# A change to a kernel

A Trainium2 kernel in raw Bass. Each change is traced through the code before it is run; then its result is given, and at the end why.

## The inputs

The reference program's inputs, by name, type and shape:

~~~text
x: float32 [4, 256, 128]
ctx_1024: float32 [4, 256, 128]
fside_1xSxS2_0: float32 [1, 256, 256]
fside_SxS2_0: float32 [256, 256]
mask_Bx1xSxS2_ik1: int32 [4, 1, 256, 256]
mask_BxS2_bk0: bool [4, 256]
g_xattn: float32 [4]
g_ffn: float32 [4]
L0_xattn_adj: float32 [256, 256]
L0_xattn_Wq: float32 [128, 128]
L0_xattn_bq: float32 [128]
L0_xattn_Wk: float32 [128, 128]
L0_xattn_bk: float32 [128]
L0_xattn_Wv: float32 [128, 128]
L0_xattn_bv: float32 [128]
L0_xattn_Wo: float32 [128, 128]
L0_xattn_bo: float32 [128]
L0_ffn_weight: float32 [128, 128]
L0_ffn_bias: float32 [128]
L1_xattn_in_proj_w: float32 [384, 128]
L1_xattn_in_proj_b: float32 [384]
L1_xattn_out_proj_w: float32 [128, 128]
L1_xattn_out_proj_b: float32 [128]
L1_ffn_w_r1: float32 [128, 32]
L1_ffn_b_r1: float32 [32]
L1_ffn_w_r2: float32 [32, 8]
L1_ffn_b_r2: float32 [8]
L1_ffn_w_h1: float32 [128, 32]
L1_ffn_b_h1: float32 [32]
L1_ffn_w_h2: float32 [32, 1]
L1_ffn_b_h2: float32 [1]
L1_ffn_expert_w1: float32 [8, 256, 64]
L1_ffn_expert_b1: float32 [8, 64]
L1_ffn_expert_w2: float32 [8, 64, 384]
L1_ffn_expert_b2: float32 [8, 384]
L1_ffn_w_s1: float32 [256, 64]
L1_ffn_b_s1: float32 [64]
L1_ffn_w_s2: float32 [64, 384]
L1_ffn_b_s2: float32 [384]
L1_ffn_shared_weight: float32 []
L1_ffn_w_f1: float32 [128, 256]
L1_ffn_b_f1: float32 [256]
L1_ffn_w_f2: float32 [256, 128]
L1_ffn_b_f2: float32 [128]
L1_ffn_integration_weight: float32 [128]
L1_ffn_mu: float32 [128]
L2_xattn_Wq: float32 [128, 128]
L2_xattn_bq: float32 [128]
L2_xattn_Wk: float32 [128, 128]
L2_xattn_bk: float32 [128]
L2_xattn_Wv: float32 [128, 128]
L2_xattn_bv: float32 [128]
L2_xattn_Wo: float32 [128, 128]
L2_xattn_bo: float32 [128]
L2_ffn_w_gate: int32 [384, 128]
L2_ffn_w_up: int32 [384, 128]
L2_ffn_w_down: int32 [128, 384]
L3_xattn_Wq: float32 [128, 512]
L3_xattn_Wkv: float32 [128, 1024]
L3_xattn_Wout: float32 [512, 128]
L3_xattn_gm: float32 [128]
L3_xattn_bm: float32 [128]
L3_xattn_gl: float32 [128]
L3_xattn_bl: float32 [128]
L3_ffn_w_gate: float32 [128, 8]
L3_ffn_c_fc: float32 [8, 128, 384]
L3_ffn_c_proj: float32 [8, 192, 128]
~~~

## The kernel

This version passes the check below. Parts that the changes do not touch are left out, as marked.

~~~python
from contextlib import ExitStack
import concourse.bass as bass
from concourse import mybir
P = 128
B, S, D = 4, 256, 128
TOK = B * S
NT = TOK // P
TPB = S // P
NC = TOK // 512
H16, DH = 16, 8
PAD = 32
HG = P // PAD
NG = H16 // HG
PW = NG * P
VW = H16 * DH + PAD - DH
# ... lines 16 to 27 left out
LG = 16
UNITS = 64
# ... lines 30 to 63 left out
    put("we1v", NE * HID1 + HID1)
    put("we2", (NE // 2 + 1) * 3 * D)
    put("be2", (NE + 1) * 3)
    put("wf1", 2 * D)
    put("wf2", 2 * D)
    put("wq3", IN3)
    put("wk3", IN3)
    put("wv3", IN3)
    put("wo3", 4 * D)
    put("wg", NE)
    put("wfc", NE * FF3)
    put("wpj", NE * 2 * D)
    return table, at
COL, NCOL = columns()
EDGES = [0, COL["wk1"][0], COL["wr1"][0], COL["wq3"][0], COL["wg"][0], NCOL]
CI, _at = {}, 0
for _n, _w in [("bk0", 1), ("bk1", 1), ("bk2", 1), ("bq0", 1), ("bq1", 1), ("bq2", 1),
               ("bv0", 4), ("bv1", 4), ("bv2", 4), ("br1", 1),
               ("bh1", 1), ("bh2", 1), ("be1", 5), ("bf1", 2), ("bf2", 1), ("iw", 1), ("mu", 1),
               ("sw", 1), ("gm", 1), ("bm", 1), ("gl", 1), ("bl", 1)]:
    CI[_n] = (_at, _w)
    _at += _w
LAG, PV_T, OTR_T, SEL_T, OUT_T = 3, 8, 9, 13, 27
PT_SLOTS = 7
LATER = [(S, 2 * S), (2 * S, 4 * S)]
REST = TOK - S
HE_AT, HE_N = [0, 9, 15], [9, 6, 6]
# ... lines 91 to 97 stand in the diff
UN = (NE,) + tuple(range(NE))
SP_SLOTS = 13
PAIR1 = ((4,), (0, 6), (0, 2), ())
PAIR2 = ((0, 4, 6), (4,), (0, 4), (2, 6))
ADDS1 = ((0, 1, 2, 3, 4, 6, 7), (2, 3, 0, 4, 5, 6), (0, 2, 4, 5, 6, 7), (0, 1, 2, 3, 4, 5, 6, 7))
ADDS2 = ((0, 2, 3, 4, 6), (0, 1, 2, 3, 4, 6, 7), (0, 2, 3, 4, 6, 7), (0, 1, 2, 4, 5, 6))
def nth(e):
    return UN.index(e) + 1
def program(nc, x_in, ctx_in, ctxT_in, w_in, adj_in, mask_in, pad_in, wint_in, out):
    with ExitStack() as stack:
        def sb(name, shape, dt=F32):
            return stack.enter_context(nc.sbuf_tensor(name, shape, dt))
        def sem(name):
            return stack.enter_context(nc.semaphore(name))
        bank = [stack.enter_context(nc.psum_tensor(f"bank{i}", [P, 512], F32)) for i in range(8)]
        W = sb("W", [P, NCOL])
        X = sb("X", [P, NT, D])
        XN = sb("XN", [P, NT, D])
        XT = sb("XT", [P, TOK])
        CT = sb("CT", [P, TOK])
        ADJ = sb("ADJ", [P, 3, TPB, S])
        PADW = sb("PADW", [P, B * S // 4], I32)
        PADM = PADW[:, :].bitcast(U8).rearrange("p (b k) -> p b k", b=B)
        ADJM = sb("ADJM", [P, B, TPB, S])
        WINT = sb("WINT", [P, 3, HID2], I32)
        ARENA = sb("ARENA", [P, 20480])
        RING = sb("RING", [P, 14, 512])
        small = sb("small", [P, 848])
        NMX = sb("NMX", [P, 2 * UNITS])
        SUMS = sb("SUMS", [P, 2 * UNITS])
        def w(name, a=0, b=None, rows=P, row0=0):
            at, width = COL[name]
            return W[row0:row0 + rows, at + a:at + (width if b is None else b)]
        def col(name, i=0, rows=P):
            at = COL["cols"][0] + CI[name][0] + i
            return W[0:rows, at:at + 1]
        ident = w("ident")
        MASK = ARENA[:, 12288:14336].bitcast(I32).rearrange("p (b q k) -> p b q k", b=B, q=TPB)
        ROWS = w("expert_row").bitcast(BF16)
        GATE = small[:, 0:8]
# ... lines 138 to 143 stand in the diff
        RSTD = small[:, 96:104]
        VE = small[:, 104:112]
        HALF = small[:, 112:120]
        AMAX = small[:, 120:122]
        AMAXR = small[:, 122:124]
        SCL = small[:, 124:126]
        UNS = small[:, 128:129]
        SWC = small[:, 130:131]
        SWI = small[:, 131:132]
        LOG = small[:, 140:204].rearrange("p (t e) -> p t e", t=NT)
        EXPL = small[:, 204:268].rearrange("p (t e) -> p t e", t=NT)
        SEL = small[:, 268:332].rearrange("p (t e) -> p t e", t=NT)
        SELB = small[:, 332:396].rearrange("p (t e) -> p t e", t=NT)
        WT8 = small[:, 396:460].rearrange("p (t e) -> p t e", t=NT)
        DEN = small[:, 468:476]
        RDEN = small[:, 476:484]
        RDEN3 = RDEN.rearrange("p (t o) -> p t o", o=1)
        NML = small[:, 484:492].rearrange("p (t o) -> p t o", o=1)
        IDXF = small[:, 492:508].rearrange("p (t k) -> p t k", t=NT)
        IWH = small[:, 536:537]
        BH2H = small[:, 535:536]
        QS = ARENA[:, 0:8192].bitcast(BF16).rearrange("p (h t) -> p h t", h=H16)
        KS = ARENA[:, 8192:12288].bitcast(BF16).rearrange("p (j t) -> p j t", j=H16 // 2)
        V = ARENA[:, 14336:14336 + NT * VW].rearrange("p (t f) -> p t f", t=NT)
        KFS = [ARENA[:, 15616:15616 + REST], ARENA[:, 15616:15616 + REST], ARENA[:, 12288:12288 + REST]]
        QF = ARENA[:, 16384:16384 + REST]
        KP = ARENA[:, 17152:18304].bitcast(BF16).rearrange("p (w t) -> p w t", w=3)
        QP = ARENA[:, 18304:19456].bitcast(BF16).rearrange("p (w t) -> p w t", w=3)
        Q32 = ARENA[:, 0:8192].rearrange("p (h t) -> p h t", h=H16)
        K32 = ARENA[:, 8192:12288].rearrange("p (j t) -> p j t", j=H16 // 2)
        BOR = small[3 * PAD:P, 720:848]
        ONE_AT = 3 * PAD + DH
        QT3 = ARENA[:, 0:4096].rearrange("p (g t) -> p g t", g=4)
        KT3 = ARENA[:, 4096:12288].rearrange("p (g b k) -> p g b k", g=4, b=B)
        V3 = ARENA[:, 12288:20480].rearrange("p (b t f) -> p b t f", b=B, t=4)
# ... lines 179 to 194 left out
        WBF = small[:, 540:572].bitcast(BF16).rearrange("p (t e) -> p t e", t=NT)
        BE2H = small[:, 508:535]
# ... lines 197 to 211 left out
        def SBANK(n):
            return bank[(0, 1, 7)[n % 3]]
# ... lines 214 to 233 left out
        MX2 = small[:, 460:468].rearrange("p (t o) -> p t o", o=1)
        s_ld = [sem(f"s_ld{i}") for i in range(len(EDGES) - 1)]
        s_ldx = sem("s_ldx")
        s_ldc = sem("s_ldc")
        s_ldcx = sem("s_ldcx")
        s_ldm = sem("s_ldm")
        s_ldw = sem("s_ldw")
        s_out = sem("s_out")
        s_dve = sem("s_dve")
        s_pool = sem("s_pool")
        s_set = sem("s_set")
        s_gate = sem("s_gate")
        s_var = sem("s_var")
        s_rstd = sem("s_rstd")
        s_xn = sem("s_xn")
        s_fa, s_ea = sem("s_fa"), sem("s_ea")
        s_fb, s_eb = sem("s_fb"), sem("s_eb")
        s_fd, s_ed = sem("s_fd"), sem("s_ed")
        s_adjm = sem("s_adjm")
        s_fk, s_ek = sem("s_fk"), sem("s_ek")
        s_kp = sem("s_kp")
        s_bk, s_bkq = sem("s_bk"), sem("s_bkq")
        s_hf, s_he = sem("s_hf"), sem("s_he")
        s_ldm2, s_ldm3 = sem("s_ldm2"), sem("s_ldm3")
        s_qp = sem("s_qp")
        s_kw, s_ks, s_kr = sem("s_kw"), sem("s_ks"), sem("s_kr")
        s_qw = [sem(f"s_qw{k}") for k in range(len(LATER))]
# ... lines 261 to 267 stand in the diff
        s_t = sem("s_t")
        s_te, s_to = sem("s_te"), sem("s_to")
        s_x = sem("s_x")
        s_am, s_amr = sem("s_am"), sem("s_amr")
        s_q8 = sem("s_q8")
        s_log = sem("s_log")
        s_far = sem("s_far")
        s_el = sem("s_el")
        s_wt = sem("s_wt")
        s_sel = sem("s_sel")
        s_f6 = sem("s_f6")
        s_h = [sem(f"s_h{p}") for p in range(4)]
        s_sp = [sem(f"s_sp{p}") for p in range(4)]
        s_gt = [sem(f"s_gt{p}") for p in range(4)]
        s_at = {p: sem(f"s_at{p}") for p in (2, 3)}
        s_rf = [sem(f"s_rf{p}") for p in range(4)]
        s_hl = [sem(f"s_hl{p}") for p in range(4)]
        s_tt = {p: sem(f"s_tt{p}") for p in (2, 3)}
        s_t1 = [sem(f"s_t1{p}") for p in range(4)]
        s_t2 = [sem(f"s_t2{p}") for p in range(4)]
        s_p1 = [sem(f"s_p1{p}") for p in range(4)]
        s_p2 = [sem(f"s_p2{p}") for p in range(4)]
        s_a1 = [sem(f"s_a1{p}") for p in range(4)]
        s_a2 = [sem(f"s_a2{p}") for p in range(4)]
        s_pad = sem("s_pad")
        s_nerr = sem("s_nerr")
        s_xnext = sem("s_xnext")
        s_int = sem("s_int")
# ... lines 296 to 307 left out
        scratch = [nc.dram_tensor(f"scratch{i}", (H16 * 6 * DH, TOK), BF16, kind="Internal").ap() for i in range(6)]
# ... lines 309 to 363 left out
        def half(c):
            return slice(c * 512, (c + 1) * 512)
        @block.sync
        def _(sp):
            sp.dma_start(CT[:, :], ctxT_in).then_inc(s_ldc, 16)
            sp.dma_start(W[:, 0:EDGES[1]], w_in[:, 0:EDGES[1]]).then_inc(s_ld[0], 16)
            sp.dma_start(X[:, :, :], x_in).then_inc(s_ldx, 16)
            sp.dma_start(ADJ[:, 0, :, :], adj_in[:, 0, :, :]).then_inc(s_ldm, 16)
            sp.dma_start(MASK[:, 0, :, :], mask_in[:, 0, :, :]).then_inc(s_ldm, 16)
            sp.dma_start(MASK[:, 1:B, :, :], mask_in[:, 1:B, :, :]).then_inc(s_ldm2, 16)
            sp.dma_start(PADW[:, :], pad_in).then_inc(s_ldm2, 16)
            def write(side, parts, slots, t0, t1, ready, n_ready, written):
                rows = scratch[side].rearrange("(h i d) t -> i h d t", h=H16, i=6)
                for part in range(3):
                    sp.wait_ge(ready, n_ready + part + 1)
                    for i in slots[part]:
                        sp.dma_start(rows[i][:, :, t0:t1], parts[:, part, t0 - S:t1 - S]).then_inc(written, 16)
            def read(side, dst, t0, t1, written, n_written, done):
                sp.wait_ge(written, n_written)
                rows = scratch[side].rearrange("(j e r) t -> e r j t", e=2, r=6 * DH)
                for e in range(2):
                    sp.dma_start(dst(e)[:, :, t0:t1], rows[e][:, :, t0:t1]).then_inc(done, 16)
            def write_keys(a):
                write(a, KP, ((0, 1, 2), (3, 4), (5,)), S, TOK, s_kp, 3 * a, s_kw)
            def read_keys(a):
                read(a, lambda e: KS[64 * e:64 * e + 48, :, :], S, 2 * S, s_kw, 96 * (a + 1), s_ks)
            def queries(a):
                for k, (t0, t1) in enumerate(LATER):
                    write(3 + a, QP, ((0, 3, 5), (1, 4), (2,)), t0, t1, s_qp, 3 * (len(LATER) * a + k), s_qw[k])
                    read(3 + a, lambda e: QS[64 * e:64 * e + 48, e::2, :], t0, t1, s_qw[k], 96 * (a + 1), s_qs[k])
# ... lines 394 to 400 stand in the diff
            for i in range(1, 5):
                sp.dma_start(W[:, EDGES[i]:EDGES[i + 1]], w_in[:, EDGES[i]:EDGES[i + 1]]).then_inc(s_ld[i], 16)
            sp.dma_start(WINT[:, :, :], wint_in).then_inc(s_ldw, 16)
            write_keys(1)
            sp.wait_ge(s_s, UNITS)
# ... lines 406 to 412 stand in the diff
            sp.dma_start(CX, ctx_in).then_inc(s_ldcx, 16)
            for c in range(NC):
                sp.wait_ge(s_x, c + 1)
                sp.dma_start(out[:, 4 * c:4 * c + 4, :], X[:, 4 * c:4 * c + 4, :]).then_inc(s_out, 16)
            sp.wait_ge(s_out, 16 * NC)
        @block.gpsimd
        def _(pool):
            n_link, n_ln = [0], [0]
            def link(ins):
                n_link[0] += 1
                ins.then_inc(s_pool, 1)
                pool.wait_ge(s_pool, n_link[0])
            def root(a=0, b=NT):
                n_ln[0] += 1
                pool.wait_ge(s_var, n_ln[0])
                nc.gpsimd.tensor_tensor(RSTD[:, a:b], VE[:, a:b], HALF[:, a:b], ALU.pow).then_inc(s_rstd, 1)
            def roots():
                root(0, TPB)
                root(TPB, NT)
            def masks(a, b0, b1):
                if a > 0:
                    pool.wait_ge(s_ldm3, 16)
                if a == 2:
                    pool.wait_ge(s_set, 3)
                for b in range(b0, b1):
                    if a == 0:
                        pool.wait_ge(s_set, 3 + b)
                    else:
                        pool.wait_ge(s_max, 2 * UNITS * (a - 1) + 32 * (b + 1))
                    for q in range(TPB):
                        if a == 0:
                            i = b * TPB + q
                            link(nc.gpsimd.tensor_scalar(ADJM[:, b, q, :], ADJM[:, b, q, :], NANQ[:, i:i + 1], None,
                                                         ALU.add))
                        elif a == 2:
                            link(nc.gpsimd.tensor_scalar(ADJM[:, b, q, :], PADM[:, b, :], -BIG, NANB[:, b:b + 1],
                                                         ALU.mult, ALU.add))
                        else:
# ... lines 451 to 463 stand in the diff
                    pool.wait_ge(done, n + 1)
                    link(nc.gpsimd.tensor_tensor(src, src, parts[:, 0, :], ALU.subtract))
                if second:
                    nc.gpsimd.tensor_copy(parts[:, 1, :], src).then_inc(done, 1)
                    pool.wait_ge(done, n + 2)
                    nc.gpsimd.tensor_tensor(parts[:, 2, :], src, parts[:, 1, :], ALU.subtract).then_inc(done, 1)
            def key_parts(a, first=True, second=True):
                pool.wait_ge(s_ek, (6, 10, 12)[a])
                pool.wait_ge(s_kw, 96 * a)
                three_parts(KFS[a], KP, s_kp, 3 * a, first, second)
            def query_parts(a):
                for k, (t0, t1) in enumerate(LATER):
                    pool.wait_ge(s_he, HE_AT[a] + 3 + k)
# ... lines 477 to 484 stand in the diff
            pool.wait_ge(s_adjm, TPB)
# ... lines 486 to 496 stand in the diff
            nc.gpsimd.partition_all_reduce(AMAXR[:, 0:1], AMAX[:, 0:1], P,
                                           bass.bass_isa.ReduceOp.max).then_inc(s_amr, 1)
            roots()
            pool.wait_ge(s_xn, 3 * NT)
            key_parts(1)
# ... lines 502 to 508 stand in the diff
            pool.wait_ge(s_kp, 9)
            nc.gpsimd.memset(RH[32:33, :], 1.0).then_inc(s_pad, 1)
            pool.wait_ge(s_pad, 1)
            masks(2, 3, B)
            def add1(p, e):
                h, k = half(p % NC), ADDS1[p].index(e)
                acc = VEL if p < NC else BACC
                if e in PAIR1[p]:
                    pool.wait_ge(s_p1[p], PAIR1[p].index(e) + 1)
                else:
                    pool.wait_ge(s_t1[p], nth(e))
                if k >= 1:
                    pool.wait_ge(s_a1[p], k)
                nc.gpsimd.tensor_tensor(acc[:, h], SP_OF(p, NE) if k == 0 else acc[:, h], SP_OF(p, e),
                                        ALU.add).then_inc(s_a1[p], 1)
            def add2(p, e):
                h, k = half(p % NC), ADDS2[p].index(e)
                if e in PAIR2[p]:
                    pool.wait_ge(s_p2[p], PAIR2[p].index(e) + 1)
                else:
                    pool.wait_ge(s_t2[p], nth(e))
                if k >= 1:
                    pool.wait_ge(s_a2[p], k)
                nc.gpsimd.tensor_tensor(GACC[:, h], AT_OF(NE) if k == 0 else GACC[:, h], AT_OF(e),
                                        ALU.add).then_inc(s_a2[p], 1)
            add1(0, 0)
# ... lines 535 to 554 left out
            add2(1, 4)
            add2(1, 6)
            add1(1, 6)
            add2(1, 7)
            add1(2, 0)
            add2(2, 0)
            add2(2, 2)
            add2(2, 3)
            add1(2, 2)
            add1(2, 4)
            add1(2, 5)
            add2(2, 4)
            add2(2, 6)
            add2(2, 7)
            add2(3, 0)
            add2(3, 1)
            add1(2, 6)
            add1(2, 7)
            add1(3, 0)
            add1(3, 1)
            add2(3, 2)
            add2(3, 4)
            add2(3, 5)
            add1(3, 2)
            add1(3, 3)
            add1(3, 4)
            add1(3, 5)
# ... lines 582 to 596 stand in the diff
            root(0, FAST)
            root(FAST, NT)
            for _ in range(3):
                root()
            root(0, FAST)
            root(FAST, NT)
        @block.scalar
        def _(act):
            ra, rb, rk, rd, rh = rings()
            def empty_xt(cuts=[(0, 512), (512, 1024)]):
                for a, b in cuts:
                    nc.scalar.activation(XT[:, a:b], ra.take(act)[:, 0:b - a], ACT.Copy).then_inc(s_ea, 1)
            def keys(a):
                for t0, t1 in KEY_CUTS:
                    nc.scalar.activation(KFS[a][:, t0 - S:t1 - S], rk.take(act)[:, 0:t1 - t0], ACT.Identity,
                                         bias=col(f"bk{a}")).then_inc(s_ek, 1)
            def first_keys(a, g0, g1):
                for g in range(g0, g1):
                    nc.scalar.activation(K32[:, 2 * g:2 * g + 2, 0:P],
                                         rk.take(act)[:, 0:S].rearrange("p (k c) -> p k c", k=2), ACT.Identity,
                                         bias=BKQ[:, g, a:a + 1]).then_inc(s_ek, 1)
            def first_queries(a, g0, g1, ring, done):
                for g in range(g0, g1):
                    nc.scalar.activation(Q32[:, 2 * g:2 * g + 2, 0:P],
                                         ring.take(act)[:, 0:S].rearrange("p (k c) -> p k c", k=2), ACT.Identity,
                                         bias=BKQ[:, g, 3 + a:4 + a], scale=float(DH) ** -0.5).then_inc(done, 1)
            def later_xt():
                for t0, t1 in LATER:
                    nc.scalar.activation(XT[:, t0:t1], rh.take(act)[:, 0:t1 - t0], ACT.Copy).then_inc(s_he, 1)
            def later_queries(a):
                for t0, t1 in LATER:
                    nc.scalar.activation(QF[:, t0 - S:t1 - S], rh.take(act)[:, 0:t1 - t0], ACT.Identity,
                                         bias=BQS[:, a:a + 1], scale=float(DH) ** -0.5).then_inc(s_he, 1)
# ... lines 630 to 638 left out
            def latents():
                for G in range(LG + 2):
                    if G < LG:
                        for j in range(4):
# ... lines 643 to 646 left out
                            nc.scalar.activation(LP_OF(u), bank[j][:, :], ACT.Exp, bias=NMX[:, u:u + 1],
                                                 accum_out=SUMS[:, u:u + 1]).then_inc(l_exp, 1)
# ... lines 649 to 654 left out
                    if 1 <= G < LG + 1:
# ... lines 656 to 664 left out
            def attention(a):
                three = a == 3
                base = UNITS * a
# ... lines 668 to 709 left out
                for t in range(UNITS + OTR_T):
                    if t < UNITS:
                        n = base + t
# ... lines 713 to 720 left out
                        act.wait_ge(s_max, 2 * n + 2)
                        if n >= 4:
                            act.wait_ge(s_t, n - 3)
                        for q in range(2):
                            nc.scalar.activation(P_OF(n)[:, q * S:(q + 1) * S], S_OF(n)[:, q, :], ACT.Exp,
                                                 bias=NMX[:, 2 * t + q:2 * t + q + 1], scale=-1.0,
                                                 accum_out=SUMS[:, 2 * t + q:2 * t + q + 1]
                                                 ).then_inc(s_exp, 1)
                    u = t - LAG
                    if 0 <= u < UNITS and u % 4 == 2:
                        n = base + u
# ... lines 732 to 735 left out
                    if t >= OTR_T and (t - OTR_T) % 4 == 0 and (t - OTR_T) // 4 < UNITS // 4:
                        g = (t - OTR_T) // 4
                        G = base // 4 + g
# ... lines 739 to 856 left out
            act.wait_ge(s_int, 2 * NC)
# ... lines 858 to 885 left out
        def _(pe):
# ... lines 887 to 895 left out
            def turn(src, t0=0, t1=NT, ring=ra, full=s_fa):
                for t in range(t0, t1):
                    if (t - t0) % 4 == 0:
                        bk = ring.fill(pe)
                    pe.wait_ge(s_xn, NT * n_xn[0] + t + 1)
# ... lines 901 to 909 left out
            def biases():
                at = COL["cols"][0] + CI["bk0"][0]
                for h in range(H16):
                    g, j = h // HG, h % HG
                    mm = nc.tensor.matmul(bank[5][PAD * j:PAD * j + PAD, 6 * g:6 * g + 6],
                                          w("ident", DH * h, DH * h + PAD), W[:, at:at + 6], start=True, stop=True)
                mm.then_inc(s_bk, 1)
            def heads(out, name, g, rhs):
                for j in range(HG):
                    f = DH * (HG * g + j)
# ... lines 920 to 925 left out
            def first_keys(a, g0, g1):
                for g in range(g0, g1):
                    heads(rk.fill(pe)[:, 0:S], f"wk{a}", g, CT[:, 0:S]).then_inc(s_fk, 1)
            def first_queries(a, g0, g1, ring, full):
                for g in range(g0, g1):
# ... lines 931 to 950 left out
            def latents():
                for G in range(LG + 2):
                    if G < LG:
# ... lines 954 to 960 left out
                    if G >= 2:
# ... lines 962 to 975 left out
                        for j in range(4):
                            r, q = 64 * (j % 2), S + j // 2 * P
                            mm = nc.tensor.matmul(bank[7][r:r + 64, q:q + P],
                                                  SUMS[:, 4 * H + j:4 * H + j + 1].to_broadcast([P, 64]),
                                                  ident, start=True, stop=True)
                        mm.then_inc(l_pv, 1)
                    if 1 <= G < LG + 1:
# ... lines 983 to 993 left out
                    if G == LG + 1:
# ... lines 995 to 1003 left out
            def attention(a):
                three = a == 3
                base = UNITS * a
# ... lines 1007 to 1039 left out
                for t in range(UNITS + SEL_T):
                    if t < UNITS:
                        n = base + t
                        b, j, g = t // 16, t % 4, t // 4 % 4
                        h = 4 * g + j
                    if t < UNITS and b == 0 and t % 2 == 0:
                        if j == 0 and g < 2:
                            pe.wait_ge(s_ek, rk.n - 1 + g)
                        elif j == 0:
                            pe.wait_ge(s_he, HE_AT[a] + HE_N[a] - 3 + g)
                        if n >= 2:
                            pe.wait_ge(s_max, 2 * n - 2)
                        for q in range(2):
                            for i in range(2):
                                r = slice(PAD * (j + i), PAD * (j + i) + DH)
                                mm = nc.tensor.matmul(
                                    SBANK(n + i)[:, q * S:(q + 1) * S].rearrange("p (k c) -> p k c", k=2),
                                    Q32[r, 2 * g + q, 0:P], K32[r, 2 * g:2 * g + 2, 0:P], start=True, stop=True)
                                if q == 1:
                                    mm.then_inc(s_s, 1)
                    if t == 1:
                        for t0, t1 in LATER:
                            turn(XN, t0 // P, t1 // P, rh, s_hf)
                    if t == 3:
                        later_queries(a)
                    if t == 4 and a == 0:
                        values(0, 0, NC, rh, s_hf)
                    if t == 4 and a == 0:
# ... lines 1068 to 1076 stand in the diff
                            pe.wait_ge(s_kr, 32 * (a + 1))
# ... lines 1078 to 1087 stand in the diff
                        if u == 0:
                            pe.wait_ge(s_ek, rk.n)
                        pe.wait_ge(s_exp, 2 * n + 2)
                        if n >= 3:
                            m = n - 3
                            if m % 4 == 2:
                                pe.wait_ge(s_te, m // 4 + 1)
                            else:
                                pe.wait_ge(s_to, m // 4 * 3 + min(m % 4 + 1, 3))
                        bk = TBANK(n)
                        for kt in range(2):
                            for q in range(2):
                                o = kt * S + q * P
                                i = q * S + kt * P
                                mm = nc.tensor.transpose(bk[:, o:o + P], P_OF(n)[:, i:i + P], ident)
                        mm.then_inc(s_t, 1)
                    k = t - PV_T
                    if k >= 0 and k % 4 <= 1 and k // 4 < UNITS // 4:
                        G, part = k // 4, k % 4
                        GG = base // 4 + G
                        b, g = G // 4, G % 4
                        if part == 0:
                            pe.wait_ge(s_te, GG + 1)
                            pe.wait_ge(s_to, 3 * GG + 3)
                            if G == 0:
                                pe.wait_ge(s_he, rh.n)
                                pe.wait_ge(s_zero, 1 if a < 2 else 2)
                            pv = la.fill(pe)
                        for j in range(4):
                            f = DH * (4 * g + j)
                            mm = nc.tensor.matmul(pv[PAD * j:PAD * j + PAD, 0:S],
                                                  V[:, 2 * b + part, f:f + PAD],
                                                  PT_OF(base + 4 * G + j)[:, part * S:(part + 1) * S],
                                                  start=(part == 0), stop=(part == 1))
                        if part == 1:
                            mm.then_inc(s_fa, 1)
                            otr_at[G] = ra.n + la.n
                    for G in range(UNITS // 4):
                        if t != sel_t(G):
                            continue
                        if G == LG - 1:
                            pe.wait_ge(s_max, 2 * (base + UNITS))
                            bk = bank[1]
                            lb.n += 1
# ... lines 1132 to 1138 stand in the diff
                            mm = nc.tensor.matmul(bk[PAD * h:PAD * h + PAD, qt * P:(qt + 1) * P],
                                                  SUMS[:, i:i + 1].to_broadcast([P, PAD]),
                                                  ident, start=True, stop=True)
                        mm.then_inc(s_fb, 1)
                    if t >= OUT_T and (t - OUT_T) % 16 < TPB and (t - OUT_T) // 16 < B - 1:
                        q = (t - OUT_T) % 16
                        if q == 0:
                            pe.wait_ge(s_eb, rb.n + lb.n)
                            if t == OUT_T:
                                pe.wait_ge(s_wo, a + 1)
                            ob = lb.fill(pe)
                        for g in range(4):
                            mm = nc.tensor.matmul(ob[:, q * D:(q + 1) * D], OTN[:, g, q * P:(q + 1) * P],
                                                  w(f"wo{a}", g * P, (g + 1) * P), start=(g == 0), stop=(g == 3))
                        if q == TPB - 1:
                            mm.then_inc(s_fb, 1)
                    if t == UNITS + PV_T - 2:
                        pe.wait_ge(s_eb, rb.n + lb.n - 1)
                        for q in range(TPB):
                            o = bank[(0, 7)[q]][:, 0:D]
                            for g in range(3):
                                nc.tensor.matmul(o, OTNL[:, g, q * P:(q + 1) * P],
                                                 w(f"wo{a}", g * P, (g + 1) * P), start=(g == 0), stop=False)
                        pe.wait_ge(s_eb, rb.n + lb.n)
                        for q in range(TPB):
                            mm = nc.tensor.matmul(bank[(0, 7)[q]][:, 0:D], OTNL[:, 3, q * P:(q + 1) * P],
                                                  w(f"wo{a}", 3 * P, 4 * P), start=False, stop=True)
# ... lines 1166 to 1171 left out
                pe.wait_ge(s_max, 2 * (base + UNITS))
# ... lines 1173 to 1222 left out
            def hidden(p, js):
                it, c = divmod(p, NC)
                if it == 1:
                    pe.wait_ge(s_int, c + 1)
# ... lines 1227 to 1248 left out
            def refine(p):
                pe.wait_ge(s_xnext, p + 1)
# ... lines 1251 to 1341 left out
            for c in range(NC):
# ... lines 1343 to 1346 left out
                pe.wait_ge(s_int, NC + c + 1)
# ... lines 1348 to 1403 left out
                nc.tensor.matmul(bk[:, 0:NT * NE], w("before"), chosen, start=True, stop=False)
# ... lines 1405 to 1438 left out
            pe.wait_ge(l_x, 2 * B)
# ... lines 1440 to 1460 left out
        def _(dve):
# ... lines 1462 to 1468 left out
            def link(ins):
                chain(ins)
                settle()
# ... lines 1472 to 1479 left out
            def normalise(src, dst, a, b, last=True):
                n_ln[0] += 1
                dve.wait_ge(s_rstd, n_ln[0])
                for t in range(a, b):
                    ins = nc.vector.tensor_scalar(dst[:, t, :], src[:, t, :], MV[:, t, 0:1], RSTD[:, t:t + 1],
                                                  ALU.subtract, ALU.mult)
                    if last:
                        ins.then_inc(s_xn, 1)
# ... lines 1488 to 1499 left out
            def mask_terms(b0, b1, done):
                n = slice(TPB * b0, TPB * b1)
# ... lines 1502 to 1522 left out
            def latents():
                for G in range(LG + 2):
                    if G < LG:
# ... lines 1526 to 1531 left out
                    for j in (0, 2):
                        if 0 <= E < LG:
# ... lines 1534 to 1547 left out
                    if G < LG:
                        dve.wait_ge(l_exp, 4 * G + 4)
                        nc.vector.reciprocal(SUMS[:, 4 * G:4 * G + 4], SUMS[:, 4 * G:4 * G + 4]).then_inc(l_rs, 1)
                    if G == LG - 2:
                        dve.wait_ge(l_x, FAST)
                        statistics(X, 0, FAST)
                    if G == LG:
# ... lines 1555 to 1560 left out
                dve.wait_ge(l_x, 2 * B)
# ... lines 1562 to 1564 left out
            def attention(a):
                three = a == 3
                base = UNITS * a
# ... lines 1568 to 1578 left out
                    latents()
                    return
                la, lb = loop_rings(ra, rb)
                for t in range(UNITS + SEL_T):
                    if t < UNITS:
                        n = base + t
                        b = t // 16
                        if a == 0 and t == 3:
                            pad_terms()
                        if a == 0 and t == W8_T:
                            nc.vector.tensor_reduce(AMAX[:, 1:2], w("w8"), AX.X, ALU.max,
                                                    apply_absolute_value=True).then_inc(s_am, 1)
                        if a == 0 and t in MASK_T:
                            more_masks(MASK_T[t])
                        dve.wait_ge(s_adjm, (a * B + b + 1) * TPB)
                        if n >= 3:
                            dve.wait_ge(s_exp, 2 * n - 4)
                        dve.wait_ge(s_s, n + 1)
                        for q in range(2):
                            nc.vector.tensor_tensor_reduce(
                                out=S_OF(n)[:, q, :], in0=SBANK(n)[:, q * S:(q + 1) * S],
                                in1=ADJM[:, b, q, :], scale=-1.0, scalar=BIG, op0=ALU.add, op1=ALU.min,
                                accum_out=NMX[:, 2 * t + q:2 * t + q + 1]).then_inc(s_max, 1)
                    u = t - LAG
                    if 0 <= u < UNITS and u % 4 != 2:
                        n = base + u
                        dve.wait_ge(s_t, n + 1)
# ... lines 1606 to 1612 stand in the diff
                    for G in range(UNITS // 4):
                        if t != sel_t(G):
                            continue
                        GG = base // 4 + G
                        if G == LG - 1:
                            statistics(X, 0, FAST)
                        src = lb.take(dve)
                        dst = OTN
                        if G >= LG - 4:
                            dst = OTNL
                        if G == LG - 1:
                            src = bank[1]
                            dve.wait_ge(s_ea, PV_AT[a] + LG)
                        nc.vector.tensor_tensor(dst[:, G % 4, :], OTR[:, GG % 2, :], src[:, 0:S],
                                                ALU.mult).then_inc(s_eb, 1)
                    if t == WO_T:
                        if a == 0:
                            dve.wait_ge(s_he, HE_AT[0] + HE_N[0] - 2)
                        else:
                            dve.wait_ge(s_ea, PV_AT[a] - 1)
                        rows = w(f"wo{a}", 3 * P, 4 * P, rows=PAD, row0=3 * PAD)
                        nc.vector.scalar_tensor_tensor(rows, BOR, w("ident", ONE_AT, ONE_AT + 1, rows=PAD,
                                                                    row0=3 * PAD), rows, ALU.mult,
                                                       ALU.add).then_inc(s_wo, 1)
                    if t > OUT_T and (t - OUT_T) % 16 == TPB - 1 and (t - OUT_T) // 16 < B - 1:
                        b = (t - OUT_T) // 16
                        src = lb.take(dve)
# ... lines 1640 to 1643 left out
                    if t == UNITS + PV_T - 2:
# ... lines 1645 to 1684 left out
            nc.vector.tensor_scalar(BQS, W[:, at:at + 3], float(DH) ** -0.5, None, ALU.mult).then_inc(s_bkq, 1)
# ... lines 1686 to 1688 left out
            nc.vector.tensor_scalar(BKQ[:, :, 3:6], src[:, :, 3:6], float(DH) ** -0.5, None,
# ... lines 1690 to 1693 left out
            dve.wait_ge(s_xn, n_xn[0])
# ... lines 1695 to 1758 left out
            def first(p, es):
                for e in es:
                    sp = SP_OF(p, e)
                    if e < NE:
                        wgt = rw.take(dve)
                        dve.wait_ge(s_sp[p], nth(e))
                        nc.vector.tensor_tensor(sp, sp, wgt[:, :], ALU.mult).then_inc(s_t1[p], 1)
                    else:
                        dve.wait_ge(s_sp[p], nth(e))
                        nc.vector.tensor_scalar(sp, sp, SWC, None, ALU.mult).then_inc(s_t1[p], 1)
# ... lines 1769 to 1809 left out
            def x_next(p):
# ... lines 1811 to 1823 left out
                nc.vector.scalar_tensor_tensor(GACC[:, h], GACC[:, h], DT / 2, cur[:, h],
                                               ALU.mult, ALU.add).then_inc(s_xnext, 1)
            def integrate(p):
# ... lines 1827 to 1829 left out
                dve.wait_ge(s_xnext, p + 1)
# ... lines 1831 to 1833 left out
                nc.vector.scalar_tensor_tensor(INT1[:, h], NERR[:, h], IWH, cur[:, h], ALU.mult,
                                               ALU.add).then_inc(s_int, 1)
                if it == 0:
                    dve.wait_ge(s_int, p + 1)
# ... lines 1838 to 1976 left out
            def weighted(e):
                if e >= 3:
                    dve.wait_ge(s_pj, e - 2)
                for c in range(NC):
                    wgt = rb.take(dve)
                    r = slice(F2 * c, F2 * c + F2)
# ... lines 1983 to 2003 left out
def counts():
    group = UNITS // 4
# ... lines 2006 to 2017 left out
_att = UNITS // 4 + B
RB_AT = [0, _att + NC, 2 * _att + NC + 1 + 2 * NC, 3 * _att + NC + 1 + 2 * NC + NT]
OUT_AT = [[RB_AT[a] + g + 1 + len([b for b in range(B) if OUT_T + 16 * b < SEL_T + 4 * g]) for g in range(16)]
# ... lines 2021 to 2025 left out
def pack(inputs):
# ... lines 2027 to 2052 left out
    def spread(a):
        a = a.reshape(H16, DH, -1)
        out = np.zeros((H16, PAD, a.shape[2]), np.float32)
        out[:, 0:DH] = a
        return out.reshape(H16 * PAD, -1)
    for a, (wq, bq, wk, bk, wv, bv, wo, bo) in enumerate(att):
# ... lines 2059 to 2111 left out
def kernel(**inputs):
# ... lines 2113 to 2120 left out
    words = np.ascontiguousarray(get("mask_BxS2_bk0")).reshape(1, B * S).view(np.int32)
    pad = np.ascontiguousarray(np.broadcast_to(words, (P, B * S // 4)))
    wint = np.stack([get("L2_ffn_w_gate").T, get("L2_ffn_w_up").T,
                     get("L2_ffn_w_down").T.reshape(3, P, D).transpose(1, 0, 2).reshape(P, HID2)], axis=1)
    arrays = {
# ... lines 2126 to 2130 left out
        "mask": np.ascontiguousarray(get("mask_Bx1xSxS2_ik1").reshape(B, TPB, P, S).transpose(2, 0, 1, 3)),
# ... lines 2132 to 2141 left out
    return np.ascontiguousarray(y.transpose(1, 0, 2)).reshape(B, S, D)
~~~

## The check

Each version is built for the chip and then run in the instruction-level simulator with its race detector on. The run must end, and the outputs must be finite and agree with the reference within bounds. A version can fail by a data race, a semaphore race, a deadlock, NaN or inf, wrong values, a read of memory that it has not written, or a refusal by the build. The simulator fills memory that was never written with NaN and refuses most reads of bytes that still belong to an earlier tile.

## Change 1, to the kernel above

~~~diff
--- before.py
+++ after.py
@@ -91,7 +91,8 @@
 WO_T = 12
 MASK_T = {5: 1, 20: 2, 36: 3}
 FAST = 6
-W8_T = 24
+W8_T = 8
+EARLY_G = 4
 def sel_t(g):
     return SEL_T + 4 * g if g < LG - 2 else UNITS + LAG
 KEY_CUTS = [(S, S + 512), (S + 512, TOK)]
@@ -138,6 +139,7 @@
         BQS = small[:, 8:11]
         BKQ = small[:, 576:600].rearrange("p (g i) -> p g i", g=4)
         WARM = small[:, 600:601]
+        MINUS = small[:, 608:616]
         NANQ, NANB = small[:, 20:28], small[:, 28:32]
         STAT = small[:, 32:80].rearrange("p (t s) -> p t s", t=NT)
         MV = small[:, 80:96].rearrange("p (t s) -> p t s", t=NT)
@@ -261,7 +263,7 @@
         s_qs = [sem(f"s_qs{k}") for k in range(len(LATER))]
         s_zero = sem("s_zero")
         s_wo = sem("s_wo")
-        s_rs = sem("s_rs")
+        s_rs, s_rp = sem("s_rs"), sem("s_rp")
         s_s = sem("s_s")
         s_max = sem("s_max")
         s_exp = sem("s_exp")
@@ -394,7 +396,6 @@
                     if k == 0:
                         read(a, lambda e: KS[64 * e:64 * e + 48, :, :], 2 * S, TOK, s_kw, 96 * (a + 1), s_kr)
             write_keys(0)
-            sp.wait_ge(s_zero, 1)
             read_keys(0)
             queries(0)
             sp.dma_start(ADJ[:, 1:3, :, :], adj_in[:, 1:3, :, :]).then_inc(s_ldm3, 16)
@@ -406,7 +407,7 @@
             read_keys(1)
             queries(1)
             write_keys(2)
-            sp.wait_ge(s_zero, 2)
+            sp.wait_ge(s_int, 2 * NC)
             read_keys(2)
             queries(2)
             sp.wait_ge(s_fa, PV_AT[2] + UNITS // 4)
@@ -451,13 +452,14 @@
                             link(nc.gpsimd.tensor_scalar(ADJM[:, b, q, :], PADM[:, b, :], -BIG, None, ALU.mult))
                         nc.gpsimd.tensor_tensor(ADJM[:, b, q, :], ADJM[:, b, q, :], ADJ[:, a, q, :],
                                                 ALU.add).then_inc(s_adjm, 1)
-            def clear_queries(h0, h1):
-                link(nc.gpsimd.memset(Q32[:, h0:h1, P:4 * P], 0.0))
-            def clear_keys():
-                link(nc.gpsimd.memset(K32[:, :, P:4 * P], 0.0))
             def clear_pads():
                 link(nc.gpsimd.memset(V[:, :, D:VW], 0.0))
                 nc.gpsimd.memset(V[:, :, D:D + 1], 1.0).then_inc(s_zero, 1)
+            def reciprocals(a, g0, g1):
+                for G in range(g0, g1):
+                    pool.wait_ge(s_exp, 2 * (UNITS * a + 4 * G + 4))
+                    nc.gpsimd.tensor_tensor(SUMS[:, 8 * G:8 * G + 8], SUMS[:, 8 * G:8 * G + 8], MINUS,
+                                            ALU.pow).then_inc(s_rp, 1)
             def three_parts(src, parts, done, n, first=True, second=True):
                 if first:
                     nc.gpsimd.tensor_copy(parts[:, 0, :], src).then_inc(done, 1)
@@ -477,8 +479,7 @@
                     pool.wait_ge(s_qw[k], 96 * a)
                     cut = slice(t0 - S, t1 - S)
                     three_parts(QF[:, cut], QP[:, :, cut], s_qp, 3 * (len(LATER) * a + k))
-            clear_queries(0, H16)
-            clear_keys()
+            link(nc.gpsimd.memset(MINUS, -1.0))
             clear_pads()
             pool.wait_ge(s_set, 1)
             roots()
@@ -486,11 +487,20 @@
             pool.wait_ge(s_xn, NT)
             key_parts(0)
             query_parts(0)
-            masks(0, 1, B)
+            masks(0, 1, 2)
             pool.wait_ge(s_am, 1)
             nc.gpsimd.partition_all_reduce(AMAXR[:, 1:2], AMAX[:, 1:2], P,
                                            bass.bass_isa.ReduceOp.max).then_inc(s_amr, 1)
-            masks(1, 0, 3)
+            masks(0, 2, 3)
+            reciprocals(0, EARLY_G, 9)
+            masks(0, 3, B)
+            reciprocals(0, 9, 10)
+            masks(1, 0, 1)
+            reciprocals(0, 10, 12)
+            masks(1, 1, 2)
+            reciprocals(0, 12, 14)
+            masks(1, 2, 3)
+            reciprocals(0, 14, LG)
             root(0, FAST)
             root(FAST, NT)
             pool.wait_ge(s_am, 2)
@@ -502,7 +512,13 @@
             query_parts(1)
             masks(1, 3, B)
             key_parts(2)
-            masks(2, 0, 3)
+            reciprocals(1, EARLY_G, 8)
+            masks(2, 0, 1)
+            reciprocals(1, 8, 12)
+            masks(2, 1, 2)
+            reciprocals(1, 12, 14)
+            masks(2, 2, 3)
+            reciprocals(1, 14, LG)
             root(0, FAST)
             root(FAST, NT)
             pool.wait_ge(s_ea, XT_AT[2])
@@ -582,15 +598,11 @@
             add1(3, 6)
             add1(3, 7)
             add2(3, 6)
-            pool.wait_ge(s_xnext, 2 * NC)
-            clear_queries(10, H16)
             pool.wait_ge(s_int, 2 * NC)
             roots()
-            pool.wait_ge(s_xn, 5 * NT)
-            clear_keys()
-            clear_queries(0, 10)
             clear_pads()
             query_parts(2)
+            reciprocals(2, EARLY_G, LG)
             pool.wait_ge(s_ldw, 16)
             pool.wait_ge(s_s, 3 * UNITS)
             nc.gpsimd.tensor_scalar(WINF, WINT[:, :, :], 1.0 / 127.0, None, ALU.mult).then_inc(s_win, 1)
@@ -1068,9 +1080,8 @@
                         out_row(a, rh, s_hf)
                     if t == 5:
                         first_queries(a, 2, NG, rh, s_hf)
-                    if t < UNITS and b > 0:
-                        pe.wait_ge(s_max, 2 * n - 4)
-                        bk = SBANK(n)
+                    if t < UNITS and b > 0 and t % 2 == 0:
+                        pe.wait_ge(s_max, 2 * n - 2)
                         if t == 16:
                             pe.wait_ge(s_ks, 32 * (a + 1))
                         if t == 32:
@@ -1078,10 +1089,13 @@
                         if t % 16 == 0:
                             pe.wait_ge(s_qs[min(b - 1, 1)], 32 * (a + 1))
                         for q in range(2):
-                            mm = nc.tensor.matmul(bk[:, q * S:(q + 1) * S],
-                                                  QS[:, h, b * S + q * P:b * S + (q + 1) * P],
-                                                  KS[:, h // 2, b * S:(b + 1) * S], start=True, stop=True)
-                        mm.then_inc(s_s, 1)
+                            for i in range(2):
+                                r = slice(64 * i, 64 * i + 6 * DH)
+                                mm = nc.tensor.matmul(SBANK(n + i)[:, q * S:(q + 1) * S],
+                                                      QS[r, h + i, b * S + q * P:b * S + (q + 1) * P],
+                                                      KS[r, h // 2, b * S:(b + 1) * S], start=True, stop=True)
+                                if q == 1:
+                                    mm.then_inc(s_s, 1)
                     u = t - LAG
                     if 0 <= u < UNITS:
                         n = base + u
@@ -1132,7 +1146,10 @@
                         else:
                             bk = lb.fill(pe)
                             pe.wait_ge(s_ea, otr_at[G])
-                        pe.wait_ge(s_rs, base // 4 + G + 1)
+                        if G < EARLY_G:
+                            pe.wait_ge(s_rs, EARLY_G * a + G + 1)
+                        else:
+                            pe.wait_ge(s_rp, (LG - EARLY_G) * a + G - EARLY_G + 1)
                         for j in range(8):
                             h, qt = j % HG, j // HG
                             i = 8 * G + 2 * h + qt
@@ -1606,7 +1623,7 @@
                         if u >= PT_SLOTS:
                             dve.wait_ge(s_fa, PV_AT[a] + (u - PT_SLOTS) // 4 + 1)
                         nc.vector.tensor_copy(PT_OF(n), TBANK(n)[:, :]).then_inc(s_to, 1)
-                    if t >= 6 and (t - 6) % 4 == 0 and (t - 6) // 4 < UNITS // 4:
+                    if t >= 6 and (t - 6) % 4 == 0 and (t - 6) // 4 < EARLY_G:
                         G = (t - 6) // 4
                         dve.wait_ge(s_exp, 2 * (base + 4 * G + 4))
                         nc.vector.reciprocal(SUMS[:, 8 * G:8 * G + 8], SUMS[:, 8 * G:8 * G + 8]).then_inc(s_rs, 1)
~~~

### Trace

1. The hunks, in order.
 - Constants: `W8_T` goes from 24 to 8; `EARLY_G = 4` is new.
 - `MINUS = small[:, 608:616]` is new, as is semaphore `s_rp`.
 - SP: `wait_ge(s_zero, 1)` before `read_keys(0)` goes; the `s_zero, 2` wait before `read_keys(2)` becomes `s_int, 2 * NC`.
 - Pool helpers: `clear_queries` and `clear_keys` go; `reciprocals` (pow by `MINUS` on `SUMS`) is new.
 - Pool start: the clears become a memset of `MINUS`. Pool masks for layers 0 to 2 are interleaved with `reciprocals`.
 - Pool before layer 2: the clears, `s_xnext` and `s_xn, 5 * NT` waits go; `reciprocals(2, 4, 16)` is added.
 - PE: scores for `b > 0` are issued in pairs, contracting 48 rows at partition 0 or 64, into `SBANK(n)` and `SBANK(n+1)`.
 - PE select: waits `s_rs` for G<4, otherwise `s_rp`. DVE reciprocals are limited to G<4.

2. Paired scores, indexing. At t=16, j=0, g=0, h=0: i=0 reads `QS[0:48, 0, ...]` and `KS[0:48, 0, ...]`; i=1 reads `QS[64:112, 1, ...]` and `KS[64:112, 0, ...]`. The reads by SP put parity e of the heads in rows `64 * e:64 * e + 48`: `QS[..., e::2, :]` and `KS[64 * e..., :, :]` from `"(j e r) t -> e r j t"`. So head 2j+e is in KS slot j, rows 64e. At t=62, h=14, i=1 gives head 15 in slot 7. The operands agree, and the dropped terms used to be multiplied by the zeros. Each operand starts at partition 0 or 64, a legal row tile.

3. Never-written bytes, now that nothing is cleared? Every column read has `b >= 1`, so t in 256..1023. `read_keys` writes S..2S, the k==0 branch writes 2S..TOK, and `queries` writes both `LATER` ranges. All reads are confined to the 48 written rows. Columns 0:256 in bf16 are the `0:P` columns of Q32 and K32 in fp32, read only through Q32/K32 at `r = PAD*(j+i)` rows, which `first_keys` and `first_queries` write on all partitions. Nothing unwritten is read.

4. Waits for those DMAs: t=16 waits `s_ks` and `s_qs[0]`; t=32 waits `s_kr` and `s_qs[1]`; t=48 waits `s_qs[1]`. All are even, so the new `t % 2 == 0` guard keeps them. Closed.

5. PSUM banks. The pair n, n+1 reuses the banks of n-3 and n-2. The wait `s_max >= 2 * n - 2` means unit n-2 has been read. For n=18 that is 34, units 0..16 done; banks of 18 and 19 were last used by 15 and 16. Row tiles of different position write different banks inside a pair, and a bank's next row tile comes only after its DVE read. The Trainium skill's PSUM page forbids different row tiles in one bank at once; that does not occur here. `s_s` is raised on q==1 for i=0, then i=1; the TensorE page says matmuls complete in program order, so count n+1 means unit n.

6. Does the earlier issue deadlock? PE at t=18 waits for DVE's max of unit 16. DVE does that first in iteration 16, needing only PE iterations up to 15 plus the pair (16, 17) already issued. No cycle.

7. `read_keys(0)` without the `s_zero` wait: it writes KS columns 256:512, which nothing clears any more. `first_keys` touches only columns 0:256. No clash.

8. `read_keys(1)` over layer 0: `s_s >= 64` still means every layer 0 score is complete.

9. `W8_T = 8`. Could `w("w8")` not be loaded yet? The reduce has no wait of its own, and where `w8` lies is left out. Segments 1 to 4 are issued by SP after `queries(0)`. Between t=8 and t=24 the printed waits add only `s_ks`, `s_qs[0]`, masks and the like, none of which orders segments 1 to 4. A dependence on one was therefore not supplied by those iterations, and nothing printed makes t=8 worse. Pool: `masks(0, 1, 2)` needs `s_set` 4 from DVE t=5, then `s_am` 1 from t=8; DVE needs mask b=1 only at t=16. Consistent.

10. Pool order in layer 0. `masks(0, 2, 3)` needs `s_set` 5 from t=20; DVE wants it at t=32. `reciprocals(0, 4, 9)` ends with G=8 at `s_exp >= 72`, units 0..35, whose masks exist. `masks(0, 3, B)` needs `s_set` 6 from DVE t=36, wanted at t=48. PE's select of G=4 is at t=29 (needs 20 units), G=8 at t=45 and G=9 at t=49; each wanted exp is older. `masks(1, 0, 1)`, `(1, 1, 2)`, `(1, 2, 3)` need `s_max` 32, 64, 96. G=13 needs unit 55 and is selected at t=65; G=14 and 15 need unit 63 and are selected at t=67. The following `root` waits on `statistics` in that last select, after the `s_rp` increments. No cycle.

11. Layer 1. Could `key_parts(2)` hold Pool, hence `s_rp`, too long? It waits `s_ek` 12, and keys(2) is counted at 11 and 12. A layer's first keys add 4, so layer 1's cannot all fit among counts 9 to 12 beside `keys(1)` and `keys(2)`; the layer's t=0 wait on `s_ek` of `rk.n - 1 + g` lies beyond 12. So keys(2) precedes the loop. `s_kw` 192 follows `key_parts(1)` on the same Pool. `masks(1, 3, B)` precedes the reciprocals. `masks(2, 0..2)` need `s_max` 160, 192, 224, each reached before the selects behind them. Closed.

12. Layer 2. All of its masks are done before the expert phase. `query_parts(2)` waits `s_he` 18 and 19, from early iterations, then reciprocals follow exps. G=4 at t=29 waits for Pool, which waits only for earlier work. `WINF` still follows.

13. Counts: `s_rs` is 4 per layer, waited as `4a + G + 1`; `s_rp` is 12 per layer, waited as `12a + G - 3`. G=15, a=2 gives 36 of 36. Each has one incrementing engine.

14. `SUMS`: Pool updates columns 8G:8G+8 after `s_exp` covers group G, and PE reads after `s_rp`. From layer 0 to 1 and from layer 1 to 2, ACT's next write to those columns comes after PE, then `s_s`, `s_max`. Both operands are fp32 in SBUF; Pool already runs `ALU.pow` for `RSTD`. `MINUS` is written under `link`, which waits for it. ACT's Exp takes the row's negated maximum from `NMX` as bias, so each sum here holds a term of about 1 and a power of -1 stays finite. `MINUS` columns 608:616 miss every printed slice of `small` (WARM ends at 601, BOR starts at 720); slices in left-out lines cannot be checked.

15. `read_keys(2)` after `s_int, 2 * NC`. Could the expert phase still read ARENA 8192:12288? The clear used to wait `s_xn, 5 * NT`, so data live after `s_int` is conceivable. `INT1` is read by PE after `s_int`, and its address is left out. ACT also waits exactly `act.wait_ge(s_int, 2 * NC)` before work whose lines are left out, which fits a region freed there. The printed lines show no overlap. QS is written only after `query_parts(2)`, hence after the new XN exists.

16. `clear_pads` without the `s_xn` wait follows `roots()`, which waits `s_var` for all of X; layer 1's V reads ended long before. PE still waits `s_zero` 2. No printed reader conflicts.

17. Weighing: no printed line gives a fault. The riskiest new access is the `read_keys(2)` DMA into KS, closed as far as shown by `sp.wait_ge(s_int, 2 * NC)`, with INT1's place and the unseen slices of `small` as the residual risk. The forecast is a pass.

Verdict before the run: it passes the check (chance of passing: 73 in 100).

### Result

The version passed the check. It also gave the right result on a Trainium2 chip.

## Why change 1 passed

A near version failed with a data race:

~~~text
RaceCondition: Single-core race (core 0)
READ(ADJM) without proper synchronization with prior op WRITE(ADJM) which is Pool instruction #46, but this READ is only synchronized with Pool instructions through #44.
Prior Instruction I-274 :  PL TensorTensor wait:S[s_pool]>=14 out=[dt.float32@ADJM_set+1536:[[2048, 128], [1, 256]]] in=[dt.float32@ADJM_set+1536:[[2048, 128], [1, 256]], dt.float32@ADJ_set:[[1536, 128], [1, 256]]] op=AluOpType.add  update:S[s_adjm]++1
[cut]
~~~

From that version to this one (the hunks that bear on the fault; 7 others are left out):

~~~diff
--- before.py
+++ after.py
@@ -500,9 +493,9 @@
                                            bass.bass_isa.ReduceOp.max).then_inc(s_amr, 1)
             masks(0, 2, 3)
-            reciprocals(0, EARLY_G, 8)
+            reciprocals(0, EARLY_G, 9)
+            masks(0, 3, B)
+            reciprocals(0, 9, 10)
             masks(1, 0, 1)
-            reciprocals(0, 8, 9)
-            masks(0, 3, B)
-            reciprocals(0, 9, 12)
+            reciprocals(0, 10, 12)
             masks(1, 1, 2)
             reciprocals(0, 12, 14)
~~~

The easiest place to break is Pool's order of mask builds. `s_adjm` is one counter, and DVE reads it by position: `dve.wait_ge(s_adjm, (a * B + b + 1) * TPB)`. That holds only if Pool finishes blocks in the order (layer, b).

The near version ran `masks(1, 0, 1)` before `masks(0, 3, B)`. After layer 0's b=0, 1 and 2 the count is 6. Layer 1's b=0 lifts it to 8, exactly DVE's wait at layer 0, b=3, while ADJM block 3 is unfinished.

The message fits. The write at `ADJM_set+1536` is b=3, q=0, because 3 × 512 = 1536. Its other input, `ADJ_set` with no offset, is layer 0. The reader is cut; likely it is DVE's `tensor_tensor_reduce` at t=48. "Only synchronized ... through #44" likely means the G=8 reciprocal, which reaches DVE through `s_rp`, PE and `s_fb`.

Here `masks(0, 3, B)` stands before `masks(1, 0, 1)`, so 8 means block 3 of layer 0. Later calls keep the order: layer 1 b=0 to 3, then layer 2 b=0 to 3. The rule comes from the code, and the message confirms its breach.

The trace in hindsight. One detail of step 10 is false: G=14 needs only unit 59 (`s_exp` 120), not unit 63, which is harmless since its select waits until t=67. Step 10 came nearest to the main risk: it traced `masks(0, 3, B)` against DVE's t=36 and t=48, but only as a search for a cycle. Step 13 counted `s_rs` and `s_rp` and left out `s_adjm`, the counter whose order the near version broke, so the main risk was never closed.

Steps 9, 11, 15 and the `small` slices in step 14 lean on left-out lines. The pass settles, for the simulator, that the early `w8` reduce, the place of `INT1` and the `MINUS` columns raise no fault. The separate chip run gave the right result.

To carry over. When work on one engine is reordered and its blocks share a counting semaphore, recount which block each waited value stands for, as well as checking for cycles: a value reached by a different block releases the reader too early.
